# A change to a kernel

A Trainium2 kernel in Tile for eight cores. Each change is traced through the code before it is run; then its result is given, and at the end why.

## The kernel

This version passes the check below.

~~~python
import concourse.bass as bass
import concourse.tile as tile
from concourse import mybir
F32 = mybir.dt.float32
BF = mybir.dt.bfloat16
ACTF = mybir.ActivationFunctionType
ALU = mybir.AluOpType
ET = mybir.EngineType
B, T, D, H = 16, 32, 256, 1024
EPS = 1.1920928955078125e-07
CORES = ("core_a", "core_b", "hbm")
def input_shard_spec():
    return {
        "x": (CORES, None, None),
        "cond_2048": (CORES, None),
        "L0_ffn_w_gate_up": (CORES, None),
        "L0_ffn_w_proj": (None, CORES),
    }
def kernel(tc, ins, outs):
    nc = tc.nc
    x, cond = ins["x"], ins["cond_2048"]
    w_ih, w_hh = ins["L0_cond_W_ih"], ins["L0_cond_W_hh"]
    b_ih, b_hh = ins["L0_cond_b_ih"], ins["L0_cond_b_hh"]
    w_gu, w_pj = ins["L0_ffn_w_gate_up"], ins["L0_ffn_w_proj"]
    out = outs[0]
    group = [list(range(8))]
    with (
        tc.sbuf_pool(name="const", bufs=1) as cp,
        tc.sbuf_pool(name="work", bufs=4) as wp,
        tc.psum_pool(name="ring", bufs=1) as rp,
        tc.psum_pool(name="psum", bufs=4) as pp,
    ):
        ident = cp.tile([128, 128], BF, name="ident")
        xt = [cp.tile([128, 256], BF, name=f"xt{c}") for c in range(4)]
        wih_rn = cp.tile([128, 2, 2, 256], BF, name="wih_rn")
        wih_z = cp.tile([128, 2, 256], BF, name="wih_z")
        whh_rn = cp.tile([128, 2, 2, 256], BF, name="whh_rn")
        whh_z = cp.tile([128, 2, 256], BF, name="whh_z")
        whv = cp.tile([128, 2, 2, 256], BF, name="whv")
        ct = cp.tile([B, 256], BF, name="ct")
        bias = cp.tile([12, 128], BF, name="bias")
        wn = cp.tile([128, 12, 64], BF, name="wn")
        x2 = cp.tile([128, 2, T * B], BF, name="x2")
        x4 = cp.tile([128, 2, T * B], BF, name="x4")
        hT = cp.tile([128, 2, T * B], BF, name="hT")
        h0 = cp.tile([128, 2, B], BF, name="h0")
        H0 = cp.tile([128, 2, B], BF, name="H0")
        wsend = cp.tile([128, 768], BF, name="wsend")
        every = cp.tile([128, 8, 768], BF, name="every")
        selz = cp.tile([12, 6], BF, name="selz")
        sel4 = cp.tile([12, 6], BF, name="sel4")
        selRZ = cp.tile([12, 2, 2, B], BF, name="selRZ")
        selN = cp.tile([12, 2, B, 2], BF, name="selN")
        tRZ = cp.tile([128, 2, 2, B], F32, name="tRZ")
        tN = cp.tile([128, 2, B, 2], F32, name="tN")
        tr = [cp.tile([128, 2, B, 2], F32, name=f"tr{i}") for i in range(2)]
        ones = cp.tile([128, 1], BF, name="ones")
        mhalf = cp.tile([128, 1], F32, name="mhalf")
        warm = cp.tile([128, 8], F32, name="warm")
        pieces = [(4 * i, 4, 4) for i in range(7)] + [(28, 2, 8), (30, 1, 8), (31, 1, 4)]
        groups = [(0, 8), (8, 8), (16, 8), (24, 6), (30, 2)]
        recv = [cp.tile([128, n, 256], BF, name=f"recv{i}") for i, (_, n) in enumerate(groups)]
        xtail = {}
        Rb = rp.tile([128, 16, 2, B], F32, name="Rb")
        Zb = rp.tile([128, 16, 2, B], F32, name="Zb")
        Nb = [rp.tile([128, 8, 2, B, 2], F32, name=f"Nb{i}") for i in range(2)]
        def xsrc(t0, n):
            return x[:, t0 : t0 + n, :].rearrange("b t d -> t b d")
        def wsrc(w, g):
            return w[:, g * 256 : g * 256 + 256].rearrange("(k p) n -> p k n", p=128)
        nc.gpsimd.dma_start(out=bias[0:6, :], in_=b_ih[:].rearrange("(m p) -> m p", p=128))
        nc.gpsimd.dma_start(out=bias[6:12, :], in_=b_hh[:].rearrange("(m p) -> m p", p=128))
        nc.gpsimd.dma_start(out=ct[:], in_=cond[:, :])
        nc.sync.dma_start(out=wih_rn[:, :, 0, :], in_=wsrc(w_ih, 0))
        nc.scalar.dma_start(out=xt[0][:], in_=xsrc(0, 8))
        nc.sync.dma_start(out=wih_rn[:, :, 1, :], in_=wsrc(w_ih, 2))
        nc.scalar.dma_start(out=whh_rn[:, :, 0, :], in_=wsrc(w_hh, 0))
        nc.sync.dma_start(out=whh_rn[:, :, 1, :], in_=wsrc(w_hh, 2))
        nc.scalar.dma_start(out=wih_z[:], in_=wsrc(w_ih, 1))
        nc.sync.dma_start(out=whh_z[:], in_=wsrc(w_hh, 1))
        nc.sync.dma_start(
            out=wn[:, 0:8, :].rearrange("p (a g) e -> p a (g e)", a=2),
            in_=w_gu[:, :].rearrange("(a p) d -> p a d", p=128),
        )
        nc.sync.dma_start(
            out=wn[:, 8:12, :].rearrange("p (a g) e -> p a (g e)", a=2),
            in_=w_pj[:, :].rearrange("(a p) h -> p a h", p=128),
        )
        for c in range(1, 4):
            nc.sync.dma_start(out=xt[c][:], in_=xsrc(8 * c, 8))
        for i, (t0, n) in enumerate(groups):
            if n == 8:
                xtail[i] = xt[t0 // 8]
            else:
                xtail[i] = cp.tile([n * B, 256], BF, name=f"xtail{i}")
                nc.sync.dma_start(out=xtail[i][:], in_=xsrc(t0, n))
        nc.gpsimd.memset(ident[:], 0.0)
        nc.gpsimd.affine_select(
            out=ident[:], in_=ident[:], compare_op=ALU.not_equal, fill=1.0,
            base=0, pattern=[[-1, 128]], channel_multiplier=1,
        )
        nc.vector.memset(warm[:], 0.0)
        nc.scalar.activation(out=warm[:], in_=warm[:], func=ACTF.Silu)
        nc.vector.memset(ones[:], 1.0 / H)
        nc.vector.memset(mhalf[:], -0.5)
        for i in range(2):
            nc.vector.memset(tr[i][:], 0.0)
        nc.gpsimd.memset(selz[:], 0.0)
        nc.gpsimd.affine_select(
            out=selz[:], in_=selz[:], compare_op=ALU.not_equal, fill=2.0,
            base=-6, pattern=[[-1, 6]], channel_multiplier=1,
        )
        nc.gpsimd.affine_select(
            out=sel4[:], in_=selz[:], compare_op=ALU.not_equal, fill=4.0,
            base=0, pattern=[[-1, 6]], channel_multiplier=1,
        )
        nc.vector.tensor_copy(
            out=selN[:, :, :, 0], in_=selz[:, 4:6].unsqueeze(2).to_broadcast([12, 2, B])
        )
        nc.vector.tensor_copy(
            out=selN[:, :, :, 1], in_=sel4[:, 4:6].unsqueeze(2).to_broadcast([12, 2, B])
        )
        nc.gpsimd.affine_select(
            out=sel4[:], in_=selz[:], compare_op=ALU.not_equal, fill=2.0,
            base=0, pattern=[[-1, 6]], channel_multiplier=1,
        )
        nc.vector.tensor_copy(
            out=selRZ[:].rearrange("p g m b -> p (g m) b"), in_=sel4[:, 0:4].unsqueeze(2).to_broadcast([12, 4, B])
        )
        with (
            tc.collective(
                replica_groups=group,
                shared_outs=[every[:]] + [r[:] for r in recv],
                sems=1 + len(groups),
            ) as cc,
            tc.manual_schedule(engines={ET.PE, ET.Activation, ET.DVE, ET.Pool}),
        ):
            def mm(o, lhsT, rhs, start=False):
                nc.tensor.matmul(o, lhsT=lhsT, rhs=rhs, start=start, stop=False, skip_group_check=True)
            pe_q, gi_q, act_q, dve_q, pool_q = [], [], [], [], []
            def x_transpose(c):
                p = pp.tile([128, 2, 128], BF, name="g")
                for k in range(2):
                    nc.tensor.transpose(p[:, k, :], xt[c][:, k * 128 : (k + 1) * 128], ident[:])
                return p
            def gi(g, t0, n, par=None):
                ts = slice(t0 * B, (t0 + n) * B)
                items = []
                for m in range(2):
                    for k in range(2):
                        def one(m=m, k=k):
                            ms = slice(m * 128, m * 128 + 128)
                            if g == 2:
                                src = x4[:, k, ts].rearrange("p (t s b) -> p t s b", s=2, b=B)[:, :, par, :]
                                q = (t0 % 16) // 2
                                mm(Nb[par][:, q : q + n // 2, m, :, 1], wih_rn[:, k, 1, ms], src)
                            else:
                                src = x2[:, k, ts].rearrange("p (t b) -> p t b", b=B)
                                dst, w = (Rb, wih_rn[:, k, 0, ms]) if g == 0 else (Zb, wih_z[:, k, ms])
                                mm(dst[:, t0 % 16 : t0 % 16 + n, m, :], w, src)
                        items.append((max(32, n * B // (2 if g == 2 else 1)), one))
                return items
            def refill(g, t0, n, par=None):
                q = t0 % 16
                if g == 2:
                    o = Nb[par][:, q // 2 : (q + n) // 2].rearrange("p t m b s -> p t (m b s)")
                    i = tN[:].rearrange("p m b s -> p (m b s)").unsqueeze(1).to_broadcast([128, n // 2, 64])
                else:
                    o = (Rb if g == 0 else Zb)[:, q : q + n].rearrange("p t m b -> p t (m b)")
                    i = tRZ[:, 0 if g == 0 else 1].rearrange("p m b -> p (m b)").unsqueeze(1).to_broadcast([128, n, 32])
                nc.scalar.copy(o, i)
            def hr(t, w, v):
                for m in range(2):
                    for k in range(2):
                        mm(Rb[:, t % 16, m, :], w[:, k, 0, m * 128 : m * 128 + 128], v[:, k, :])
            def hn(t, w, v):
                for m in range(2):
                    for k in range(2):
                        mm(Nb[t % 2][:, (t % 16) // 2, m, :, :], w[:, k, 1, m * 128 : m * 128 + 128],
                           v[:, k, :].unsqueeze(2).to_broadcast([128, B, 2]))
            def hz(t, v):
                for m in range(2):
                    for k in range(2):
                        mm(Zb[:, t % 16, m, :], whh_z[:, k, m * 128 : m * 128 + 128], v[:, k, :])
            hm = [cp.tile([128, 8, n * B], BF, name=f"hm{i}") for i, (_, n) in enumerate(groups)]
            sq = [cp.tile([128, 8, n * B], BF, name=f"sq{i}") for i, (_, n) in enumerate(groups)]
            todo = [8 * n for _, n in groups]
            live = [0]
            def unit(i, j0):
                t0, n, nj = pieces[i]
                nt = n * B
                gr = [q for q, (g0, gn) in enumerate(groups) if g0 <= t0 < g0 + gn][0]
                off = (t0 - groups[gr][0]) * B
                st = {}
                def pe(a):
                    if a == 0:
                        st["g"] = pp.tile([128, 2, nj, nt], F32, name="g")
                    j = j0 + a
                    for s in range(2):
                        for k in range(2):
                            o = k * 256 + (j % 2) * 128
                            mm(st["g"][:, s, a, :], every[:, 4 * s + j // 2, o : o + 128], hT[:, k, t0 * B : t0 * B + nt],
                               start=a == 0 and s == 0 and k == 0)
                    if a == nj - 1:
                        act_q.append((60 + nj * nt * 0.84, b))
                def b():
                    sl = wp.tile([128, nj, nt], BF, name="sl")
                    nc.scalar.activation(out=sl[:], in_=st["g"][:, 0], func=ACTF.Silu, scale=0.5)
                    hj = hm[gr][:, j0 : j0 + nj, off : off + nt]
                    def c():
                        nc.vector.tensor_mul(hj, sl[:], st["g"][:, 1])
                        live[0] -= 1
                    def d():
                        nc.vector.tensor_mul(sq[gr][:, j0 : j0 + nj, off : off + nt], hj, hj)
                        todo[gr] -= nj * n
                        if todo[gr] == 0:
                            pe_q[0:0] = [(288, lambda j=j: proj(gr, j), j == 0) for j in range(8)]
                    dve_q.append((70 + nj * nt * 1.04, c))
                    dve_q.append((70 + nj * nt * 0.52, d))
                return [(4 * max(32, nt), lambda a=a: pe(a), a == 0) for a in range(nj)]
            po = {}
            def proj(i, j):
                t0, n = groups[i]
                nt = n * B
                if j == 0:
                    po[i] = pp.tile([128, 257], F32, name="g")
                    for jj in range(8):
                        mm(po[i][:nt, 256:257], sq[i][:, jj, :], ones[:], start=jj == 0)
                p = po[i]
                mm(p[:nt, 0:256], hm[i][:, j, :], every[:, j, 512:768])
                if j == 0:
                    ms = wp.tile([128, 1], F32, name="ms")
                    inv = wp.tile([128, 1], F32, name="inv")
                    ot = wp.tile([128, 256], BF, name="ot")
                    st = {"f": f"{i}"}
                    def e():
                        nc.vector.tensor_scalar_add(ms[:nt], p[:nt, 256:257], 4 * EPS)
                        pool_q.append(lambda: nc.gpsimd.tensor_tensor(
                            out=inv[:nt], in0=ms[:nt], in1=mhalf[:nt], op=ALU.pow))
                    po[i, "v"] = (inv, ot)
                    dve_q.insert(0, (75, e))
                if j == 7:
                    inv, ot = po[i, "v"]
                    def f(h):
                        cs = slice(128 * h, 128 * h + 128)
                        nc.vector.scalar_tensor_tensor(out=ot[:nt, cs], in0=p[:nt, cs], scalar=inv[:nt],
                                                       in1=xtail[i][:nt, cs], op0=ALU.mult, op1=ALU.add)
                        if h:
                            live[0] -= 1
                            pool_q.append(lambda: send(i, ot))
                    dve_q.append((260, lambda: f(0)))
                    dve_q.append((260, lambda: f(1)))
            def send(i, ot):
                t0, n = groups[i]
                nt = n * B
                cc.remote_dma_broadcast_einops(recv[i][:], ot[:nt], remote_sem=cc.sems[1 + i],
                                               repeat="R (t b) f -> S (R b) t f", sizes={"t": n, "b": B})
                cc.wait_inc(cc.sems[1 + i], 16, acquire=[recv[i][:]])
                nc.sync.dma_start(out=out[:, t0 : t0 + n, :], in_=recv[i][:])
            def run_pe(budget):
                while pe_q and budget > 0:
                    cost, f, need = pe_q[0]
                    if need and live[0] >= 4:
                        break
                    pe_q.pop(0)
                    live[0] += need
                    f()
                    budget -= cost
            def flush(q, budget=None):
                while q:
                    if budget is not None:
                        if q[0][0] > budget:
                            break
                        budget -= q[0][0]
                        q.pop(0)[1]()
                    else:
                        q.pop(0)()
            asum = cp.tile([128, 12], F32, name="asum")
            sc = cp.tile([128, 12], BF, name="scl")
            hf = cp.tile([128, 2, 12], F32, name="hf")
            m1 = cp.tile([128, 12, 64], BF, name="m1")
            m2 = cp.tile([128, 12, 64], BF, name="m2")
            wq = cp.tile([128, 12, 64], BF, name="wq")
            qdone = []
            def quant_items():
                qs = [slice(4 * i, 4 * i + 4) for i in range(3)]
                def bc(v, q):
                    return v[:, q].unsqueeze(2).to_broadcast([128, 4, 64])
                def red(q):
                    nc.vector.tensor_reduce(out=asum[:, q], in_=wn[:, q], axis=mybir.AxisListType.X, op=ALU.add,
                                            apply_absolute_value=True)
                def scales():
                    nc.vector.tensor_scalar(out=sc[:], in0=asum[:], scalar1=1.0 / 64, scalar2=1e-8, op0=ALU.mult, op1=ALU.max)
                    nc.vector.tensor_scalar_mul(hf[:, 0], sc[:], 0.5)
                    nc.vector.tensor_scalar_mul(hf[:, 1], sc[:], -0.5)
                def cmp1(q):
                    nc.vector.tensor_tensor(out=m1[:, q], in0=wn[:, q], in1=bc(hf[:, 0], q), op=ALU.is_gt)
                def cmp2(q):
                    nc.vector.tensor_tensor(out=m2[:, q], in0=wn[:, q], in1=bc(hf[:, 1], q), op=ALU.is_lt)
                    def pl():
                        nc.gpsimd.tensor_tensor(out=m1[:, q], in0=m1[:, q], in1=m2[:, q], op=ALU.subtract)
                        nc.gpsimd.tensor_tensor(out=wq[:, q], in0=m1[:, q], in1=bc(sc, q), op=ALU.mult)
                        qdone.append(q)
                    pool_q.append(pl)
                its = [(330, lambda q=q: red(q)) for q in qs] + [(200, scales)]
                for q in qs:
                    its += [(330, lambda q=q: cmp1(q)), (330, lambda q=q: cmp2(q))]
                return its
            def quant_transpose():
                p = pp.tile([128, 768], BF, name="g")
                w = wq[:].rearrange("p g e -> p (g e)")
                for k in range(2):
                    for a in range(2):
                        nc.tensor.transpose(p[:, k * 256 + a * 128 : k * 256 + a * 128 + 128],
                                            w[:, a * 256 + k * 128 : a * 256 + k * 128 + 128], ident[:])
                for a in range(2):
                    nc.tensor.transpose(p[:, 512 + a * 128 : 640 + a * 128], w[:, 512 + a * 128 : 640 + a * 128], ident[:])
                act_q.insert(0, (380, lambda: (nc.scalar.copy(wsend[:, 384:768], p[:, 384:768]), pool_q.append(wgather))))
                act_q.insert(0, (380, lambda: nc.scalar.copy(wsend[:, 0:384], p[:, 0:384])))
            def wgather():
                cc.remote_dma_broadcast_einops(every[:], wsend[:], remote_sem=cc.sems[0], repeat="R p f -> S p R f")
                cc.wait_inc(cc.sems[0], 16, acquire=[every[:]])
            def open_bank(dst, n, s, w):
                mm(dst, bias[:], s.unsqueeze(1).to_broadcast([12, n, w]), start=True)
            sN = selN[:].rearrange("p m b s -> p (m b s)")
            open_bank(Rb[:].rearrange("p t m b -> p t (m b)"), 16, selRZ[:, 0].rearrange("p m b -> p (m b)"), 32)
            open_bank(Nb[0][:].rearrange("p t m b s -> p t (m b s)"), 8, sN, 64)
            p0 = x_transpose(0)
            nc.vector.tensor_scalar_mul(x2[:, :, 0:32], p0[:, :, 0:32], 2.0)
            nc.vector.tensor_scalar_mul(x4[:, :, 0:32], p0[:, :, 0:32], 4.0)
            pc = pp.tile([128, 2, B], BF, name="g")
            for k in range(2):
                nc.tensor.transpose(pc[:, k, :], ct[:, k * 128 : (k + 1) * 128], ident[:B, :B])
            nc.vector.tensor_scalar_mul(H0[:], pc[:], 2.0)
            nc.vector.tensor_copy(h0[:], pc[:])
            nc.vector.tensor_scalar_mul(x2[:, :, 32:128], p0[:, :, 32:128], 2.0)
            nc.vector.tensor_scalar_mul(x4[:, :, 32:128], p0[:, :, 32:128], 4.0)
            for _, f in gi(0, 0, 2) + gi(2, 0, 2, 0):
                f()
            nc.gpsimd.tensor_scalar_mul(whv[:], whh_rn[:], 0.5)
            dve_q.extend(quant_items())
            wt, queued = None, set()
            fill, refills = [], []
            h_prev = h0[:]
            u = v = None
            ob = None
            for t in range(T):
                Rt, Nt, Zt = Rb[:, t % 16], Nb[t % 2][:, (t % 16) // 2], Zb[:, t % 16]
                trt = tr[t % 2]
                if t == 0:
                    hr(0, whh_rn, H0)
                    hn(0, whh_rn, H0)
                    open_bank(Zb[:].rearrange("p t m b -> p t (m b)"), 16, selRZ[:, 1].rearrange("p m b -> p (m b)"), 32)
                    for _, f in gi(1, 0, 2):
                        f()
                    hz(0, H0)
                else:
                    hr(t, whh_rn, u)
                    hn(t, whh_rn, u)
                    hz(t, Hs)
                nc.scalar.activation(out=trt[:, :, :, 1], in_=Rt, func=ACTF.Tanh, scale=0.25)
                if t:
                    flush(dve_q, 480)
                nc.vector.tensor_tensor_scan(
                    out=Nt.rearrange("p m b s -> p (m b s)"), data0=trt[:].rearrange("p m b s -> p (m b s)"),
                    data1=Nt.rearrange("p m b s -> p (m b s)"), initial=0.0, op0=ALU.mult, op1=ALU.add)
                tz = wp.tile([128, 2, B], F32, name="tz")
                nc.scalar.activation(out=tz[:], in_=Zt, func=ACTF.Tanh, scale=0.25)
                if refills:
                    a = refills.pop(0)
                    refill(*a)
                    gi_q.extend(gi(*a))
                v = wp.tile([128, 2, B], BF, name="v")
                nc.vector.scalar_tensor_tensor(out=v[:], in0=tz[:], scalar=1.0, in1=h_prev, op0=ALU.add, op1=ALU.mult)
                if t:
                    flush(dve_q, 210)
                nc.scalar.activation(out=Nt[:, :, :, 1], in_=Nt[:, :, :, 1], func=ACTF.Tanh, scale=0.25)
                u = wp.tile([128, 2, B], BF, name="u")
                nc.vector.scalar_tensor_tensor(out=u[:], in0=tz[:], scalar=1.0, in1=Nt[:, :, :, 1], op0=ALU.subtract,
                                               op1=ALU.mult, reverse0=True)
                Hs = hT[:, :, t * B : (t + 1) * B]
                nc.vector.scalar_tensor_tensor(out=Hs, in0=v[:], scalar=1.0 if t == 0 else 0.5, in1=u[:],
                                               op0=ALU.mult, op1=ALU.add)
                if t == 0:
                    open_bank(Nb[1][:].rearrange("p t m b s -> p t (m b s)"), 8, sN, 64)
                    for _, f in gi(2, 0, 2, 1) + gi(0, 2, 6) + gi(1, 2, 6) + gi(2, 2, 6, 1):
                        f()
                    fill.append((2, 2, 6, 0))
                    pt = pp.tile([128, 128], F32, name="g")
                    mm(pt[:, 0:64], bias[:], selN[:].rearrange("p m b s -> p (m b s)"), start=True)
                    mm(pt[:, 64:128], bias[:], selRZ[:].rearrange("p g m b -> p (g m b)"))
                    act_q.append((160, lambda: nc.scalar.copy(tN[:].rearrange("p m b s -> p (m b s)"), pt[:, 0:64])))
                    act_q.append((160, lambda: nc.scalar.copy(tRZ[:].rearrange("p g m b -> p (g m b)"), pt[:, 64:128])))
                if 1 <= t <= 3:
                    p = x_transpose(t)
                    cs = slice(t * 128, t * 128 + 128)
                    act_q.append((300, lambda cs=cs, p=p: nc.scalar.mul(out=x2[:, :, cs], in_=p[:], mul=2.0)))
                    act_q.append((300, lambda cs=cs, p=p: nc.scalar.mul(out=x4[:, :, cs], in_=p[:], mul=4.0)))
                if 1 <= t <= 3:
                    fill.extend([(0, 8 * t, 8), (1, 8 * t, 8), (2, 8 * t, 8, 0), (2, 8 * t, 8, 1)] if t == 1 else [])
                if t == 9:
                    fill.extend([(0, 16, 8), (1, 16, 8), (2, 16, 8, 0), (2, 16, 8, 1)])
                if t == 17:
                    fill.extend([(0, 24, 8), (1, 24, 8), (2, 24, 8, 0), (2, 24, 8, 1)])
                for j, a in enumerate(fill):
                    if a[0] != 2 or a[3] != t % 2:
                        if a[1] >= 16:
                            refills.append(a)
                        else:
                            gi_q.extend(gi(*a))
                        fill.pop(j)
                        break
                if len(qdone) == 3 and wt is None:
                    wt = t
                    quant_transpose()
                for i, (t0, n, nj) in enumerate(pieces):
                    if i not in queued and t >= t0 + n and wt is not None and t >= wt + 5:
                        queued.add(i)
                        for j0 in range(0, 8, nj):
                            pe_q.extend(unit(i, j0))
                spent = 0
                while gi_q and spent < 300:
                    cost, f = gi_q.pop(0)
                    f()
                    spent += cost
                run_pe((1000 if wt is None or t < wt + 8 else 1300) - spent)
                flush(act_q, 620)
                flush(pool_q)
                if t + 1 < T:
                    hr(t + 1, whh_rn if t == 0 else whv, v)
                    hn(t + 1, whh_rn if t == 0 else whv, v)
                h_prev = Hs
            for i, (t0, n, nj) in enumerate(pieces):
                if i not in queued:
                    for j0 in range(0, 8, nj):
                        pe_q.extend(unit(i, j0))
            while pe_q or act_q or dve_q or pool_q:
                run_pe(1100)
                flush(act_q, 1e9)
                flush(dve_q, 1e9)
                flush(pool_q)
~~~

## The check

Each version is built for the chip and then run in the instruction-level simulator with its race detector on. The run must end, and the outputs must be finite and agree with the reference within bounds. A version can fail by a data race, a semaphore race, a deadlock, NaN or inf, wrong values, a read of memory that it has not written, or a refusal by the build. The simulator fills memory that was never written with NaN and refuses most reads of bytes that still belong to an earlier tile. Tile gives a tile its slot at its first write; tiles of one tag take their slots in the order in which the code first writes them, while other ready work may be reordered; a deadlock over slots is found when the kernel is built.

## Change 1, to the kernel above

~~~diff
--- before.py
+++ after.py
@@ -32,10 +32,9 @@
     ):
         ident = cp.tile([128, 128], BF, name="ident")
         xt = [cp.tile([128, 256], BF, name=f"xt{c}") for c in range(4)]
-        wih_rn = cp.tile([128, 2, 2, 256], BF, name="wih_rn")
-        wih_z = cp.tile([128, 2, 256], BF, name="wih_z")
-        whh_rn = cp.tile([128, 2, 2, 256], BF, name="whh_rn")
-        whh_z = cp.tile([128, 2, 256], BF, name="whh_z")
+        wih = cp.tile([128, 2, 768], BF, name="wih")
+        whh_rz = cp.tile([128, 2, 512], BF, name="whh_rz")
+        whh_n = cp.tile([128, 2, 256], BF, name="whh_n")
         whv = cp.tile([128, 2, 2, 256], BF, name="whv")
         ct = cp.tile([B, 256], BF, name="ct")
         bias = cp.tile([12, 128], BF, name="bias")
@@ -47,8 +46,7 @@
         H0 = cp.tile([128, 2, B], BF, name="H0")
         wsend = cp.tile([128, 768], BF, name="wsend")
         every = cp.tile([128, 8, 768], BF, name="every")
-        selz = cp.tile([12, 6], BF, name="selz")
-        sel4 = cp.tile([12, 6], BF, name="sel4")
+        eye2 = cp.tile([12, 12], BF, name="eye2")
         selRZ = cp.tile([12, 2, 2, B], BF, name="selRZ")
         selN = cp.tile([12, 2, B, 2], BF, name="selN")
         tRZ = cp.tile([128, 2, 2, B], F32, name="tRZ")
@@ -66,18 +64,15 @@
         Nb = [rp.tile([128, 8, 2, B, 2], F32, name=f"Nb{i}") for i in range(2)]
         def xsrc(t0, n):
             return x[:, t0 : t0 + n, :].rearrange("b t d -> t b d")
-        def wsrc(w, g):
-            return w[:, g * 256 : g * 256 + 256].rearrange("(k p) n -> p k n", p=128)
+        def wsrc(w, lo, hi):
+            return w[:, lo:hi].rearrange("(k p) n -> p k n", p=128)
+        nc.sync.dma_start(out=wih[:], in_=wsrc(w_ih, 0, 768))
+        nc.scalar.dma_start(out=ct[:], in_=cond[:, :])
         nc.gpsimd.dma_start(out=bias[0:6, :], in_=b_ih[:].rearrange("(m p) -> m p", p=128))
         nc.gpsimd.dma_start(out=bias[6:12, :], in_=b_hh[:].rearrange("(m p) -> m p", p=128))
-        nc.gpsimd.dma_start(out=ct[:], in_=cond[:, :])
-        nc.sync.dma_start(out=wih_rn[:, :, 0, :], in_=wsrc(w_ih, 0))
-        nc.scalar.dma_start(out=xt[0][:], in_=xsrc(0, 8))
-        nc.sync.dma_start(out=wih_rn[:, :, 1, :], in_=wsrc(w_ih, 2))
-        nc.scalar.dma_start(out=whh_rn[:, :, 0, :], in_=wsrc(w_hh, 0))
-        nc.sync.dma_start(out=whh_rn[:, :, 1, :], in_=wsrc(w_hh, 2))
-        nc.scalar.dma_start(out=wih_z[:], in_=wsrc(w_ih, 1))
-        nc.sync.dma_start(out=whh_z[:], in_=wsrc(w_hh, 1))
+        nc.sync.dma_start(out=xt[0][:], in_=xsrc(0, 8))
+        nc.scalar.dma_start(out=whh_rz[:], in_=wsrc(w_hh, 0, 512))
+        nc.sync.dma_start(out=whh_n[:], in_=wsrc(w_hh, 512, 768))
         nc.sync.dma_start(
             out=wn[:, 0:8, :].rearrange("p (a g) e -> p a (g e)", a=2),
             in_=w_gu[:, :].rearrange("(a p) d -> p a d", p=128),
@@ -94,39 +89,28 @@
             else:
                 xtail[i] = cp.tile([n * B, 256], BF, name=f"xtail{i}")
                 nc.sync.dma_start(out=xtail[i][:], in_=xsrc(t0, n))
-        nc.gpsimd.memset(ident[:], 0.0)
+        nc.vector.memset(warm[:], 0.0)
+        nc.vector.memset(ident[:], 0.0)
+        nc.vector.memset(eye2[:], 0.0)
+        nc.scalar.activation(out=warm[:], in_=warm[:], func=ACTF.Silu)
         nc.gpsimd.affine_select(
             out=ident[:], in_=ident[:], compare_op=ALU.not_equal, fill=1.0,
             base=0, pattern=[[-1, 128]], channel_multiplier=1,
         )
-        nc.vector.memset(warm[:], 0.0)
-        nc.scalar.activation(out=warm[:], in_=warm[:], func=ACTF.Silu)
+        nc.gpsimd.affine_select(
+            out=eye2[:], in_=eye2[:], compare_op=ALU.not_equal, fill=2.0,
+            base=0, pattern=[[-1, 12]], channel_multiplier=1,
+        )
         nc.vector.memset(ones[:], 1.0 / H)
         nc.vector.memset(mhalf[:], -0.5)
         for i in range(2):
             nc.vector.memset(tr[i][:], 0.0)
-        nc.gpsimd.memset(selz[:], 0.0)
-        nc.gpsimd.affine_select(
-            out=selz[:], in_=selz[:], compare_op=ALU.not_equal, fill=2.0,
-            base=-6, pattern=[[-1, 6]], channel_multiplier=1,
-        )
-        nc.gpsimd.affine_select(
-            out=sel4[:], in_=selz[:], compare_op=ALU.not_equal, fill=4.0,
-            base=0, pattern=[[-1, 6]], channel_multiplier=1,
-        )
-        nc.vector.tensor_copy(
-            out=selN[:, :, :, 0], in_=selz[:, 4:6].unsqueeze(2).to_broadcast([12, 2, B])
-        )
-        nc.vector.tensor_copy(
-            out=selN[:, :, :, 1], in_=sel4[:, 4:6].unsqueeze(2).to_broadcast([12, 2, B])
-        )
-        nc.gpsimd.affine_select(
-            out=sel4[:], in_=selz[:], compare_op=ALU.not_equal, fill=2.0,
-            base=0, pattern=[[-1, 6]], channel_multiplier=1,
-        )
-        nc.vector.tensor_copy(
-            out=selRZ[:].rearrange("p g m b -> p (g m) b"), in_=sel4[:, 0:4].unsqueeze(2).to_broadcast([12, 4, B])
-        )
+        def rows(lo, n):
+            return eye2[:, lo : lo + n].unsqueeze(2).to_broadcast([12, n, B])
+        nc.vector.tensor_tensor(out=selRZ[:].rearrange("p g m b -> p (g m) b"), in0=rows(0, 4), in1=rows(6, 4), op=ALU.add)
+        nc.vector.tensor_copy(out=selN[:, :, :, 0], in_=rows(10, 2))
+        nc.vector.scalar_tensor_tensor(out=selN[:, :, :, 1], in0=rows(4, 2), scalar=2.0, in1=rows(10, 2),
+                                       op0=ALU.mult, op1=ALU.add)
         with (
             tc.collective(
                 replica_groups=group,
@@ -143,23 +127,31 @@
                 for k in range(2):
                     nc.tensor.transpose(p[:, k, :], xt[c][:, k * 128 : (k + 1) * 128], ident[:])
                 return p
-            def gi(g, t0, n, par=None):
+            def gi(g, t0, n, par=None, start=False):
                 ts = slice(t0 * B, (t0 + n) * B)
+                q = t0 % 16
                 items = []
                 for m in range(2):
                     for k in range(2):
                         def one(m=m, k=k):
-                            ms = slice(m * 128, m * 128 + 128)
+                            w = wih[:, k, g * 256 + m * 128 : g * 256 + m * 128 + 128]
+                            st = start and m == 0 and k == 0
                             if g == 2:
                                 src = x4[:, k, ts].rearrange("p (t s b) -> p t s b", s=2, b=B)[:, :, par, :]
-                                q = (t0 % 16) // 2
-                                mm(Nb[par][:, q : q + n // 2, m, :, 1], wih_rn[:, k, 1, ms], src)
+                                mm(Nb[par][:, q // 2 : (q + n) // 2, m, :, 1], w, src, start=st)
                             else:
                                 src = x2[:, k, ts].rearrange("p (t b) -> p t b", b=B)
-                                dst, w = (Rb, wih_rn[:, k, 0, ms]) if g == 0 else (Zb, wih_z[:, k, ms])
-                                mm(dst[:, t0 % 16 : t0 % 16 + n, m, :], w, src)
+                                mm((Rb if g == 0 else Zb)[:, q : q + n, m, :], w, src, start=st)
                         items.append((max(32, n * B // (2 if g == 2 else 1)), one))
                 return items
+            def bias_mm(g, t0, n, par=None):
+                q = t0 % 16
+                if g == 2:
+                    mm(Nb[par][:, q // 2 : (q + n) // 2].rearrange("p t m b s -> p t (m b s)"), bias[:],
+                       selN[:].rearrange("p m b s -> p (m b s)").unsqueeze(1).to_broadcast([12, n // 2, 64]))
+                else:
+                    mm((Rb if g == 0 else Zb)[:, q : q + n].rearrange("p t m b -> p t (m b)"), bias[:],
+                       selRZ[:, g].rearrange("p m b -> p (m b)").unsqueeze(1).to_broadcast([12, n, 32]))
             def refill(g, t0, n, par=None):
                 q = t0 % 16
                 if g == 2:
@@ -167,21 +159,28 @@
                     i = tN[:].rearrange("p m b s -> p (m b s)").unsqueeze(1).to_broadcast([128, n // 2, 64])
                 else:
                     o = (Rb if g == 0 else Zb)[:, q : q + n].rearrange("p t m b -> p t (m b)")
-                    i = tRZ[:, 0 if g == 0 else 1].rearrange("p m b -> p (m b)").unsqueeze(1).to_broadcast([128, n, 32])
+                    i = tRZ[:, g].rearrange("p m b -> p (m b)").unsqueeze(1).to_broadcast([128, n, 32])
                 nc.scalar.copy(o, i)
-            def hr(t, w, v):
+            def wb(g, half, m, k):
+                ms = slice(m * 128, m * 128 + 128)
+                if half:
+                    return whv[:, k, 0 if g == 0 else 1, ms]
+                if g == 2:
+                    return whh_n[:, k, ms]
+                return whh_rz[:, k, g * 256 + m * 128 : g * 256 + m * 128 + 128]
+            def hr(t, half, v):
                 for m in range(2):
                     for k in range(2):
-                        mm(Rb[:, t % 16, m, :], w[:, k, 0, m * 128 : m * 128 + 128], v[:, k, :])
-            def hn(t, w, v):
+                        mm(Rb[:, t % 16, m, :], wb(0, half, m, k), v[:, k, :])
+            def hn(t, half, v):
                 for m in range(2):
                     for k in range(2):
-                        mm(Nb[t % 2][:, (t % 16) // 2, m, :, :], w[:, k, 1, m * 128 : m * 128 + 128],
+                        mm(Nb[t % 2][:, (t % 16) // 2, m, :, :], wb(2, half, m, k),
                            v[:, k, :].unsqueeze(2).to_broadcast([128, B, 2]))
             def hz(t, v):
                 for m in range(2):
                     for k in range(2):
-                        mm(Zb[:, t % 16, m, :], whh_z[:, k, m * 128 : m * 128 + 128], v[:, k, :])
+                        mm(Zb[:, t % 16, m, :], wb(1, False, m, k), v[:, k, :])
             hm = [cp.tile([128, 8, n * B], BF, name=f"hm{i}") for i, (_, n) in enumerate(groups)]
             sq = [cp.tile([128, 8, n * B], BF, name=f"sq{i}") for i, (_, n) in enumerate(groups)]
             todo = [8 * n for _, n in groups]
@@ -277,35 +276,41 @@
                         q.pop(0)()
             asum = cp.tile([128, 12], F32, name="asum")
             sc = cp.tile([128, 12], BF, name="scl")
-            hf = cp.tile([128, 2, 12], F32, name="hf")
+            hf = cp.tile([128, 12], F32, name="hf")
+            sg = cp.tile([128, 12, 64], BF, name="sg")
+            aw = cp.tile([128, 12, 64], BF, name="aw")
             m1 = cp.tile([128, 12, 64], BF, name="m1")
-            m2 = cp.tile([128, 12, 64], BF, name="m2")
             wq = cp.tile([128, 12, 64], BF, name="wq")
-            qdone = []
-            def quant_items():
-                qs = [slice(4 * i, 4 * i + 4) for i in range(3)]
-                def bc(v, q):
-                    return v[:, q].unsqueeze(2).to_broadcast([128, 4, 64])
-                def red(q):
-                    nc.vector.tensor_reduce(out=asum[:, q], in_=wn[:, q], axis=mybir.AxisListType.X, op=ALU.add,
-                                            apply_absolute_value=True)
-                def scales():
-                    nc.vector.tensor_scalar(out=sc[:], in0=asum[:], scalar1=1.0 / 64, scalar2=1e-8, op0=ALU.mult, op1=ALU.max)
-                    nc.vector.tensor_scalar_mul(hf[:, 0], sc[:], 0.5)
-                    nc.vector.tensor_scalar_mul(hf[:, 1], sc[:], -0.5)
-                def cmp1(q):
-                    nc.vector.tensor_tensor(out=m1[:, q], in0=wn[:, q], in1=bc(hf[:, 0], q), op=ALU.is_gt)
-                def cmp2(q):
-                    nc.vector.tensor_tensor(out=m2[:, q], in0=wn[:, q], in1=bc(hf[:, 1], q), op=ALU.is_lt)
-                    def pl():
-                        nc.gpsimd.tensor_tensor(out=m1[:, q], in0=m1[:, q], in1=m2[:, q], op=ALU.subtract)
-                        nc.gpsimd.tensor_tensor(out=wq[:, q], in0=m1[:, q], in1=bc(sc, q), op=ALU.mult)
-                        qdone.append(q)
-                    pool_q.append(pl)
-                its = [(330, lambda q=q: red(q)) for q in qs] + [(200, scales)]
-                for q in qs:
-                    its += [(330, lambda q=q: cmp1(q)), (330, lambda q=q: cmp2(q))]
-                return its
+            qwork = [("red", i) for i in range(6)] + [("scales", 0)] + [("cmp", i) for i in range(6)] + [("mul", i) for i in range(6)]
+            qcost = {"red": 133, "scales": 80, "cmp": 133, "mul": 67}
+            def bc(v, q):
+                return v[:, q].unsqueeze(2).to_broadcast([128, q.stop - q.start, 64])
+            def qsign(q):
+                nc.scalar.activation(out=sg[:, q], in_=wn[:, q], func=ACTF.Sign)
+            def qabs(q):
+                nc.scalar.activation(out=aw[:, q], in_=wn[:, q], func=ACTF.Abs)
+            def quant(budget):
+                while qwork and budget >= 66 + qcost[qwork[0][0]]:
+                    kind, i0 = qwork.pop(0)
+                    cost, i1 = 66 + qcost[kind], i0 + 1
+                    while qwork and qwork[0][0] == kind and cost + qcost[kind] <= budget:
+                        i1 = qwork.pop(0)[1] + 1
+                        cost += qcost[kind]
+                    budget -= cost
+                    q = slice(2 * i0, 2 * i1)
+                    if kind == "red":
+                        nc.vector.tensor_reduce(out=asum[:, q], in_=wn[:, q], axis=mybir.AxisListType.X, op=ALU.add,
+                                                apply_absolute_value=True)
+                    elif kind == "scales":
+                        nc.vector.tensor_scalar(out=sc[:], in0=asum[:], scalar1=1.0 / 64, scalar2=1e-8, op0=ALU.mult, op1=ALU.max)
+                        nc.vector.tensor_scalar_mul(hf[:], sc[:], 0.5)
+                        for p in range(3):
+                            p = slice(4 * p, 4 * p + 4)
+                            nc.gpsimd.tensor_tensor(out=sg[:, p], in0=sg[:, p], in1=bc(sc, p), op=ALU.mult)
+                    elif kind == "cmp":
+                        nc.vector.tensor_tensor(out=m1[:, q], in0=aw[:, q], in1=bc(hf, q), op=ALU.is_gt)
+                    else:
+                        nc.vector.tensor_mul(wq[:, q], m1[:, q], sg[:, q])
             def quant_transpose():
                 p = pp.tile([128, 768], BF, name="g")
                 w = wq[:].rearrange("p g e -> p (g e)")
@@ -320,25 +325,28 @@
             def wgather():
                 cc.remote_dma_broadcast_einops(every[:], wsend[:], remote_sem=cc.sems[0], repeat="R p f -> S p R f")
                 cc.wait_inc(cc.sems[0], 16, acquire=[every[:]])
-            def open_bank(dst, n, s, w):
-                mm(dst, bias[:], s.unsqueeze(1).to_broadcast([12, n, w]), start=True)
-            sN = selN[:].rearrange("p m b s -> p (m b s)")
-            open_bank(Rb[:].rearrange("p t m b -> p t (m b)"), 16, selRZ[:, 0].rearrange("p m b -> p (m b)"), 32)
-            open_bank(Nb[0][:].rearrange("p t m b s -> p t (m b s)"), 8, sN, 64)
-            p0 = x_transpose(0)
-            nc.vector.tensor_scalar_mul(x2[:, :, 0:32], p0[:, :, 0:32], 2.0)
-            nc.vector.tensor_scalar_mul(x4[:, :, 0:32], p0[:, :, 0:32], 4.0)
             pc = pp.tile([128, 2, B], BF, name="g")
             for k in range(2):
                 nc.tensor.transpose(pc[:, k, :], ct[:, k * 128 : (k + 1) * 128], ident[:B, :B])
             nc.vector.tensor_scalar_mul(H0[:], pc[:], 2.0)
             nc.vector.tensor_copy(h0[:], pc[:])
-            nc.vector.tensor_scalar_mul(x2[:, :, 32:128], p0[:, :, 32:128], 2.0)
-            nc.vector.tensor_scalar_mul(x4[:, :, 32:128], p0[:, :, 32:128], 4.0)
-            for _, f in gi(0, 0, 2) + gi(2, 0, 2, 0):
-                f()
-            nc.gpsimd.tensor_scalar_mul(whv[:], whh_rn[:], 0.5)
-            dve_q.extend(quant_items())
+            p0 = x_transpose(0)
+            for lo, hi in ((0, 64), (64, 128)):
+                nc.vector.tensor_scalar_mul(x2[:, :, lo:hi], p0[:, :, lo:hi], 2.0)
+                nc.vector.tensor_scalar_mul(x4[:, :, lo:hi], p0[:, :, lo:hi], 4.0)
+            def now(items):
+                for _, f in items:
+                    f()
+            def quarter(c):
+                t0 = 4 * c
+                its = []
+                for g, par in ((0, None), (2, 0), (2, 1), (1, None)):
+                    its += gi(g, t0, 4, par) + [(128, lambda g=g, par=par: bias_mm(g, t0, 4, par))]
+                return its
+            now(gi(0, 0, 4, start=True))
+            bias_mm(0, 0, 4)
+            now(gi(2, 0, 4, 0, start=True))
+            bias_mm(2, 0, 4, 0)
             wt, queued = None, set()
             fill, refills = [], []
             h_prev = h0[:]
@@ -348,19 +356,21 @@
                 Rt, Nt, Zt = Rb[:, t % 16], Nb[t % 2][:, (t % 16) // 2], Zb[:, t % 16]
                 trt = tr[t % 2]
                 if t == 0:
-                    hr(0, whh_rn, H0)
-                    hn(0, whh_rn, H0)
-                    open_bank(Zb[:].rearrange("p t m b -> p t (m b)"), 16, selRZ[:, 1].rearrange("p m b -> p (m b)"), 32)
-                    for _, f in gi(1, 0, 2):
-                        f()
+                    hr(0, False, H0)
+                    now(gi(1, 0, 4, start=True))
+                    bias_mm(1, 0, 4)
+                    hn(0, False, H0)
                     hz(0, H0)
                 else:
-                    hr(t, whh_rn, u)
-                    hn(t, whh_rn, u)
+                    hr(t, False, u)
+                    hn(t, False, u)
                     hz(t, Hs)
                 nc.scalar.activation(out=trt[:, :, :, 1], in_=Rt, func=ACTF.Tanh, scale=0.25)
-                if t:
-                    flush(dve_q, 480)
+                if t == 1:
+                    for g, w in ((0, whh_rz[:, :, 0:256]), (1, whh_n[:])):
+                        nc.vector.tensor_scalar_mul(whv[:, :, g, :], w, 0.5)
+                elif t:
+                    quant(480) if qwork else flush(dve_q, 480)
                 nc.vector.tensor_tensor_scan(
                     out=Nt.rearrange("p m b s -> p (m b s)"), data0=trt[:].rearrange("p m b s -> p (m b s)"),
                     data1=Nt.rearrange("p m b s -> p (m b s)"), initial=0.0, op0=ALU.mult, op1=ALU.add)
@@ -373,7 +383,7 @@
                 v = wp.tile([128, 2, B], BF, name="v")
                 nc.vector.scalar_tensor_tensor(out=v[:], in0=tz[:], scalar=1.0, in1=h_prev, op0=ALU.add, op1=ALU.mult)
                 if t:
-                    flush(dve_q, 210)
+                    quant(210) if qwork else flush(dve_q, 210)
                 nc.scalar.activation(out=Nt[:, :, :, 1], in_=Nt[:, :, :, 1], func=ACTF.Tanh, scale=0.25)
                 u = wp.tile([128, 2, B], BF, name="u")
                 nc.vector.scalar_tensor_tensor(out=u[:], in0=tz[:], scalar=1.0, in1=Nt[:, :, :, 1], op0=ALU.subtract,
@@ -382,35 +392,31 @@
                 nc.vector.scalar_tensor_tensor(out=Hs, in0=v[:], scalar=1.0 if t == 0 else 0.5, in1=u[:],
                                                op0=ALU.mult, op1=ALU.add)
                 if t == 0:
-                    open_bank(Nb[1][:].rearrange("p t m b s -> p t (m b s)"), 8, sN, 64)
-                    for _, f in gi(2, 0, 2, 1) + gi(0, 2, 6) + gi(1, 2, 6) + gi(2, 2, 6, 1):
-                        f()
-                    fill.append((2, 2, 6, 0))
+                    now(gi(2, 0, 4, 1, start=True))
+                    bias_mm(2, 0, 4, 1)
+                    for f in (qsign, qabs):
+                        act_q.extend([(305, lambda f=f, p=p: f(slice(4 * p, 4 * p + 4))) for p in range(3)])
+                if t in (1, 4, 6):
+                    gi_q.extend(quarter({1: 1, 4: 2, 6: 3}[t]))
+                if 3 <= t <= 5:
+                    p = x_transpose(t - 2)
+                    cs = slice((t - 2) * 128, (t - 1) * 128)
+                    act_q.insert(0, (300, lambda cs=cs, p=p: nc.scalar.mul(out=x2[:, :, cs], in_=p[:], mul=2.0)))
+                    act_q.insert(0, (300, lambda cs=cs, p=p: nc.scalar.mul(out=x4[:, :, cs], in_=p[:], mul=4.0)))
+                if t == 7:
                     pt = pp.tile([128, 128], F32, name="g")
                     mm(pt[:, 0:64], bias[:], selN[:].rearrange("p m b s -> p (m b s)"), start=True)
                     mm(pt[:, 64:128], bias[:], selRZ[:].rearrange("p g m b -> p (g m b)"))
                     act_q.append((160, lambda: nc.scalar.copy(tN[:].rearrange("p m b s -> p (m b s)"), pt[:, 0:64])))
                     act_q.append((160, lambda: nc.scalar.copy(tRZ[:].rearrange("p g m b -> p (g m b)"), pt[:, 64:128])))
-                if 1 <= t <= 3:
-                    p = x_transpose(t)
-                    cs = slice(t * 128, t * 128 + 128)
-                    act_q.append((300, lambda cs=cs, p=p: nc.scalar.mul(out=x2[:, :, cs], in_=p[:], mul=2.0)))
-                    act_q.append((300, lambda cs=cs, p=p: nc.scalar.mul(out=x4[:, :, cs], in_=p[:], mul=4.0)))
-                if 1 <= t <= 3:
-                    fill.extend([(0, 8 * t, 8), (1, 8 * t, 8), (2, 8 * t, 8, 0), (2, 8 * t, 8, 1)] if t == 1 else [])
-                if t == 9:
-                    fill.extend([(0, 16, 8), (1, 16, 8), (2, 16, 8, 0), (2, 16, 8, 1)])
-                if t == 17:
-                    fill.extend([(0, 24, 8), (1, 24, 8), (2, 24, 8, 0), (2, 24, 8, 1)])
+                if t >= 8 and t % 4 == 0 and t + 8 < T:
+                    fill.extend([(0, t + 8, 4), (1, t + 8, 4), (2, t + 8, 4, 0), (2, t + 8, 4, 1)])
                 for j, a in enumerate(fill):
                     if a[0] != 2 or a[3] != t % 2:
-                        if a[1] >= 16:
-                            refills.append(a)
-                        else:
-                            gi_q.extend(gi(*a))
+                        refills.append(a)
                         fill.pop(j)
                         break
-                if len(qdone) == 3 and wt is None:
+                if not qwork and wt is None:
                     wt = t
                     quant_transpose()
                 for i, (t0, n, nj) in enumerate(pieces):
@@ -419,7 +425,7 @@
                         for j0 in range(0, 8, nj):
                             pe_q.extend(unit(i, j0))
                 spent = 0
-                while gi_q and spent < 300:
+                while gi_q and spent < 640:
                     cost, f = gi_q.pop(0)
                     f()
                     spent += cost
@@ -427,8 +433,8 @@
                 flush(act_q, 620)
                 flush(pool_q)
                 if t + 1 < T:
-                    hr(t + 1, whh_rn if t == 0 else whv, v)
-                    hn(t + 1, whh_rn if t == 0 else whv, v)
+                    hr(t + 1, t > 0, v)
+                    hn(t + 1, t > 0, v)
                 h_prev = Hs
             for i, (t0, n, nj) in enumerate(pieces):
                 if i not in queued:
~~~

### Trace

1. Hunks in order.
   - Weights: `wih` [128,2,768], `whh_rz` [128,2,512] and `whh_n` [128,2,256] replace four tiles.
   - `eye2` [12,12] replaces `selz` and `sel4`.
   - DMAs are merged, and `ct` moves from the gpsimd queue to the scalar queue.
   - The `ident` memset moves to VectorE, and the selectors are rebuilt from `eye2`.
   - `gi` gains `start`, `bias_mm` is new, and `refill` indexes `tRZ[:, g]`.
   - `wb` selects weights for `hr`, `hn` and `hz`.
   - Quantisation uses `sg`, `aw`, a one-sided `hf` and a work list `qwork`.
   - `open_bank` goes. Banks Rb, Zb and Nb open with a starting `gi`, and later columns come from `quarter`.
   - `whv` is written by VectorE at t=1.
   - x transposes move to t=3..5, `pt` to t=7, fills to blocks of four steps, and the `gi_q` budget to 640.

2. Weights. `wsrc(w_ih, 0, 768)` gives [p,k,n], and `gi` takes `wih[:, k, g * 256 + m * 128 ...]`. Column group 0 is r, 1 is z, 2 is n, as the old loads had them. `whh_rz` holds groups 0 and 1, and `whh_n` holds group 2. `wb(1, False, ...)` starts at column 256, which is z. For `whv`, slot 0 comes from `whh_rz[:, :, 0:256]` and slot 1 from `whh_n`, matching `0 if g == 0 else 1`.

3. Does the scalar queue handle `ct`? A casting DMA belongs to GpSimd, as the Trainium skill's DMA page states. The dtype of `cond` is not printed. Every other matrix already reaches a BF tile through sync or scalar without a cast, so a plain copy is the likely case. The doubt stays small but cannot be closed from a line.

4. Selectors. `affine_select` on p−j fills 2 on the diagonal. `selRZ` = `rows(0, 4)` + `rows(6, 4)`: 2 at rows j and j+6, the old content. `selN[..., 0]` has 2 at rows 10,11. `selN[..., 1]` has 4 at rows 4,5 and 2 at rows 10,11. All bytes of `eye2` are zeroed first by VectorE, and Tile orders that against Pool. Values match.

5. Does a partial opening lose bias or leave stale sums? The Trainium skill's PSUM page says that a starting matmul clears the bits of the whole bank, and that a later one overwrites where the bit is clear and adds where it is set, per column addressed. Rb: m=0,k=0 starts on columns of t=0..3; m=0,k=1 adds; m=1,k=0 overwrites; m=1,k=1 adds; `bias_mm` adds. Nb[0]: `gi` touches only s=1, then `bias_mm` covers both halves, adding on s=1 and overwriting on s=0. `hn` then adds to both. Each bank is started once, before any other access: Rb and Nb[0] before the loop, Zb before `hz(0, H0)`, Nb[1] before `hn(1, False, v)`.

6. Is each quarter issued before its first step? Costs: r is 4·64+128=384, each n is 4·32+128=256, z is 384, total 1280. At t=1 the loop issues r and n0, reaching 640, and stops; at t=2 n1 and z. Steps 4..7 first meet `hr(4)` at the end of t=3, which is later. Quarter 2 runs at t=4 and 5, needed from the end of t=7; quarter 3 at t=6 and 7, needed from the end of t=11.

7. Who writes x2 and x4 before those reads? Quarter 1 reads columns 64..127, written by VectorE before the loop. Quarter 2 reads 128..191. `x_transpose(1)` is at t=3, and its two 300-cost copies sit at the head of `act_q`, within 620, so they are issued at the end of t=3. `x_transpose(2)` and `(3)` follow at t=4 and 5, well before the refills at t=9 and later.

8. `act_q` by hand. After t=0 it holds six 305 items; two go per trip, so `sg` is finished at t=1 and `aw` at t=2. Then the x copies take t=3..5.

9. `qwork` by hand. t=1: only the 210 call, one red. t=2: three reds, then one. t=3: the sixth red (199), then scales (146), leaving 135; the 210 call takes one cmp. t=4: three cmp and one. t=5: one cmp, three mul, then two. t=6: the last mul. Scales issues the Pool product on `sg` at t=3, after all Sign writes; cmp reads `aw` after t=2. `asum` is complete before scales. `wq` covers 12 groups before `quant_transpose` at t=6.

10. Quantised value. `m1` is |w| > 0.5·sc, and `sg` is sign(w)·sc, so the product is sc, 0 or −sc, as the subtraction gave. Sign and Abs are ScalarE functions in the skill's list of budgets. Pool operands are all in SBUF.

11. Do refills read unwritten `tRZ` or `tN`? At t=6, one 380 copy runs. At t=7 the second 380 and the `tN` copy run (540); `tRZ` does not fit. At t=8 it runs. The first refill is at t=9. Also at t=7 the second copy appends `wgather`, and `flush(pool_q)` issues it; units start at t=11.

12. Do refills overwrite live columns? At t=8 the block t0=16 is queued, and its four refills fall at t=9..12 on slots of steps 0..3. Parity at t=10 picks par 1, at t=11 par 0. The block queued at t=20, t0=28, lands on steps 12..15 during t=21..24, needed from 27. Each costs 256 or 128 in `gi_q`, below 640. Bits are set everywhere by the first pass, so matmuls add onto the ScalarE copy; the copied bias includes both n halves.

13. `whv` is written in t=1 before `hr(2, True, v)` at the end of t=1. At t=0, `hr(1, False, v)` uses the unscaled weights, matching `h0` and scalar 1.0.

14. Tag `g` slots, in order: `pc`, `p0`, three transposes, the quant tile, `pt`, then units with `proj`'s `po[i]` tiles among them. The readers of each tile before the units are issued no later than two trips on, before a fifth tile follows: `pt` is done at t=8, units begin at t=11; from then on `if need and live[0] >= 4` holds a fifth tile back. No cycle forms. Removed names (`selz`, `open_bank`, `sN`, `qdone`, `m2`) have no remaining use.

15. Weighing. The riskiest new access is the Nb half that `gi` leaves untouched, and `bias_mm` over both halves before `hn` closes it. The work lists finish in time by count. What remains is the unprinted dtype of `cond` and builder acceptance of Sign. The forecast is a pass.

Verdict before the run: it passes the check (chance of passing: 85 in 100).

### Result

The version passed the check.

## Why change 1 passed

A near version read memory that it had not written, or went out of bounds:

~~~text
concourse.bass_interp.WorkerFailure: Worker process crashed during simulation: 1 (exit code 1), 2 (exit code 1), 3 (exit code 1), 4 (exit code 1), 5 (exit code 1), 6 (exit code 1), 7 (exit code 1), 8 (exit code 1)
Worker 1 raised RuntimeError: Attempt to read data for sbuf tensor x2_118 (id: 18) accessed memory that's uninitialized
(The other workers' errors are in this exception's `raised`, and on stderr.)
~~~

From that version to this one:

~~~diff
--- before.py
+++ after.py
@@ -395,15 +395,13 @@
                     now(gi(2, 0, 4, 1, start=True))
                     bias_mm(2, 0, 4, 1)
-                    act_q.append((420, lambda: qsign(slice(0, 6))))
-                    act_q.append((420, lambda: qsign(slice(6, 12))))
-                    act_q.append((420, lambda: qabs(slice(0, 6))))
-                    act_q.append((420, lambda: qabs(slice(6, 12))))
-                if 1 <= t <= 3:
-                    gi_q.extend(quarter(t))
-                if 2 <= t <= 4:
-                    p = x_transpose(t - 1)
-                    cs = slice((t - 1) * 128, t * 128)
-                    act_q.append((300, lambda cs=cs, p=p: nc.scalar.mul(out=x2[:, :, cs], in_=p[:], mul=2.0)))
-                    act_q.append((300, lambda cs=cs, p=p: nc.scalar.mul(out=x4[:, :, cs], in_=p[:], mul=4.0)))
+                    for f in (qsign, qabs):
+                        act_q.extend([(305, lambda f=f, p=p: f(slice(4 * p, 4 * p + 4))) for p in range(3)])
+                if t in (1, 4, 6):
+                    gi_q.extend(quarter({1: 1, 4: 2, 6: 3}[t]))
+                if 3 <= t <= 5:
+                    p = x_transpose(t - 2)
+                    cs = slice((t - 2) * 128, (t - 1) * 128)
+                    act_q.insert(0, (300, lambda cs=cs, p=p: nc.scalar.mul(out=x2[:, :, cs], in_=p[:], mul=2.0)))
+                    act_q.insert(0, (300, lambda cs=cs, p=p: nc.scalar.mul(out=x4[:, :, cs], in_=p[:], mul=4.0)))
                 if t == 7:
                     pt = pp.tile([128, 128], F32, name="g")
~~~

The easiest place to break is the order in which the x transposes fill `x2` and the `gi` matmuls read it. Both run from work lists, and in a trip the loop `while gi_q and spent < 640` stands before `flush(act_q, 620)`. A read must therefore be issued in a later trip than its copy. This follows from the code.

Here `x_transpose(1)` comes at t=3. Its two 300-cost copies are put in front with `act_q.insert(0, ...)`, and 600 fits 620, so columns 128 to 255 are written in that trip. `if t in (1, 4, 6)` queues quarter 2, the first reader of them, at t=4, and quarter 3 at t=6.

The near version queued `quarter(t)` at t=1 to 3. Quarter 1 costs 1280 and fills t=1 and t=2, so quarter 2's first matmuls were issued at t=3. The four 420-cost items went one per trip, at t=0 to t=3. The copies of `x_transpose(1)`, appended behind them at t=2, were issued only at t=4. Quarter 2 thus came before any write of its columns, which fits the message about `x2_118`. The message does not name the reader; the r matmul of quarter 2 is likely. The simulator's pass settles nothing about the chip.

The trace in hindsight. Step 7 decided it: it set quarter 2 at t=4 against copies issued at the end of t=3, the order that the near version reversed. Step 6 supplied the 1280 cost and the 640 split, and step 8 the emptied list. One sentence of step 8 is wrong as worded: trip t=0 itself flushes two of the six 305 items, so four are left after it; the finish trips it gives, t=1 and t=2, are right. Step 15 ranked the untouched half of Nb as the riskiest access, although the near run points to step 7's `x2` order. The open doubts of steps 3 and 15, the unprinted dtype of `cond` on the scalar queue and the builder's acceptance of Sign, are settled for the build and simulator by the pass.

To carry over. When a change moves producers and consumers between budgeted work lists, drain each list by hand trip by trip, in the order the loop drains them, and check that the copy is issued before the first matmul that reads its columns.
